# A change to a kernel

A Trainium2 kernel in raw Bass. Each change is traced through the code before it is run; then its result is given, and at the end why.

## The inputs

From the reference program:

~~~python
kernel_name = 'mk_flamingo_gated_d2_seqx_r8_d9e3c0'
~~~

The reference program's inputs, by name, type and shape:

~~~text
x: float32 [4, 256, 128]
ctx_1024: float32 [4, 256, 128]
g_xattn: float32 [2]
g_ffn: float32 [2]
L0_xattn_W_q: float32 [128, 128]
L0_xattn_W_k: float32 [128, 128]
L0_xattn_W_v: float32 [128, 128]
L0_xattn_b_v: float32 [128]
L0_xattn_W_o: float32 [128, 128]
L0_xattn_b_o: float32 [128]
L0_ffn_A: float32 [6, 100, 16]
L0_ffn_B: float32 [6, 16, 128]
L0_ffn_w_gate: float32 [128, 6]
L0_ffn_wt_w: float32 [128, 128]
L0_ffn_wt_b: float32 [128]
L0_ffn_wd_w: float32 [128, 128]
L0_ffn_wd_b: float32 [128]
L0_ffn_scale: float32 [1]
L1_xattn_Wq: float32 [128, 512]
L1_xattn_Wk: float32 [128, 512]
L1_xattn_Wv: float32 [128, 512]
L1_xattn_Wo: float32 [512, 128]
L1_xattn_bo: float32 [128]
L1_ffn_W1: float32 [8, 128, 512]
L1_ffn_b1: float32 [8, 512]
L1_ffn_W2: float32 [8, 512, 128]
L1_ffn_b2: float32 [8, 128]
L1_ffn_Wr: float32 [128, 8]
L1_ffn_br: float32 [8]
L1_ffn_gamma: float32 [128]
L1_ffn_beta: float32 [128]
~~~

## The kernel

This version passes the check below. Parts that the changes do not touch are left out, as marked.

~~~python
from contextlib import ExitStack
import concourse.bass as bass
from concourse import mybir
B, S, D = 4, 256, 128
P = 128
NT = B * S // P
H0, D0 = 16, 8
NX, NL, NR = 6, 100, 16
EL, ELT = 120, 5
H1, D1 = 8, 64
NE, F = 8, 512
FT = F // P
# ... lines 13 to 16 left out
BIG = 1.0e30
EPS_LN = 1e-5
EPS_LOG = 1.1920928955078125e-07
V_G, V_BO0, V_BO1, V_WDB, V_GAM, V_BET, V_BR, V_SC = 0, 4, 132, 260, 388, 516, 644, 652
NVEC = 653
C_ID, C_MASK, C_L0, C_W6, C_IOTA = 0, 128, 384, 389, 395
NCONST = 403
E0 = 17
# ... lines 25 to 65 stand in the diff
    fp32, bf16, u32 = mybir.dt.float32, mybir.dt.bfloat16, mybir.dt.uint32
    ALU = mybir.AluOpType
    ACT = mybir.ActivationFunctionType
# ... lines 69 to 75 stand in the diff
            return ctx.enter_context(nc.sbuf_tensor(name, shape, dt))
        def sem(name):
            return ctx.enter_context(nc.semaphore(name))
        W0 = sb("W0", [P, 3, P])
        WO0 = sb("WO0", [P, P])
        AB = sb("AB", [NR, NX * (NL + P)])
        WTD = sb("WTD", [P, 2, P])
        TG = sb("TG", [P, 606])
# ... lines 84 to 89 left out
        CST = sb("CST", [P, NCONST])
        ident = CST[:, C_ID:C_ID + P]
# ... lines 92 to 96 left out
        X = sb("X", [P, NT, D])
        XH = sb("XH", [P, NT, D])
        XT = sb("XT", [P, B * S])
        CT = sb("CT", [P, B * S])
        ST = sb("ST", [P, NT, 6])
        MV = sb("MV", [P, NT, 2])
        VE = sb("VE", [P, NT])
        RS = sb("RS", [P, NT])
# ... lines 105 to 108 left out
        BIGF = QK[:, :, :, :].rearrange("p a b n -> p (a b n)").bitcast(fp32)
        PARTS = sb("PARTS", [P, 2, 12, S], bf16)
        VA = sb("VA", [P, NT, H0, 32])
        PT0 = sb("PT0", [P, 3, 4, 384])
        VAF = VA[:, :, :, :].rearrange("p a b c -> p (a b c)")
# ... lines 114 to 119 left out
        OTS = PARTF[:, 0:1024].rearrange("p (a n) -> p a n", a=2)
        RC0 = sb("RC0", [P, 2, 8])
        OD = sb("OD", [P, 2, 2, P])
        ODT = sb("ODT", [P, 2, S])
        VT = sb("VT", [P, NX * NL])
        VP = sb("VP", [EL, ELT, P])
# ... lines 126 to 133 stand in the diff
        RM0 = sb("RM0", [P, NT])
        PTE = VAF[0:EL, 2048:3328].rearrange("p (a t n) -> p a t n", a=2, t=ELT)
        DL = BIGF[:, 10240:10752].rearrange("p (a n) -> p a n", a=2)
        WS = BIGF[:, 10752:11008]
        CE = VAF[:, 3328:3584]
        ZE = VAF[:, 3584:3840]
        LNV = VAF[:, 3840:4096]
        KT1 = sb("KT1", [P, 4, B * S])
        V1 = sb("V1", [P, NT, F])
        QT1 = VAF[:, 0:2048].rearrange("p (c h s) -> p c h s", c=4, h=2)
        OT1 = PT0F[:, 0:2048].rearrange("p (a c s) -> p a c s", a=2, c=4)
        PR = BIGF[:, 0:3072].rearrange("p (a h i j) -> p a h i j", a=3, h=2, i=2)
# ... lines 146 to 150 left out
        SM1 = sb("SM1", [P, 2, 4])
        RC1 = sb("RC1", [P, 2, 4])
# ... lines 153 to 172 left out
        def banks(k, n=512):
            return PSF[:, 512 * k:512 * k + n]
        misc = banks(7)
        d_x = [sem(f"d_x_{i}") for i in range(2)]
        d_c, d_ctx, d_w0, d_vec = map(sem, ("d_c", "d_ctx", "d_w0", "d_vec"))
        d_w1, d_ab, d_late = map(sem, ("d_w1", "d_ab", "d_late"))
        s_cst, s_tanh, s_qz = map(sem, ("s_cst", "s_tanh", "s_qz"))
        s_xbo = sem("s_xbo")
        s_mv, s_rstd, s_xh, s_xt = map(sem, ("s_mv", "s_rstd", "s_xh", "s_xt"))
        s_mp7, s_mc7 = sem("s_misc_full"), sem("s_misc_free")
        s_qk, s_hi, s_res, s_parts = map(sem, ("s_qk", "s_hi", "s_res", "s_parts"))
        s_v0p, s_v0, s_va0 = sem("s_v0p"), sem("s_v0"), sem("s_va0")
        d_one, s_zero, s_one = sem("d_one"), sem("s_zero"), sem("s_one")
        d_scr = [sem(f"d_scr_{b}") for b in range(B)]
        d_qk = [sem(f"d_qk_{b}") for b in range(B)]
        d_shift = [sem(f"d_shift_{b}") for b in range(B)]
# ... lines 189 to 194 stand in the diff
        s_lg, s_te, s_pe, s_pte, s_ptec, s_acc, s_dl = map(
            sem, ("s_lg", "s_te", "s_pe", "s_pte", "s_ptec", "s_acc", "s_dl"))
        s_ce, s_cg, s_ln, s_ws = map(sem, ("s_ce", "s_cg", "s_ln", "s_ws"))
        s_s1, s_nm1, s_e1, s_p1, s_t1, s_pt1a, s_pt1d, s_av1, s_ot1 = map(
            sem, ("s_s1", "s_nm1", "s_e1", "s_p1", "s_t1", "s_pt1a", "s_pt1d", "s_av1", "s_ot1"))
        s_q1, s_lgr, s_er, s_idx, s_dd, s_e2, s_oh, s_oht, s_b1s = map(
            sem, ("s_q1", "s_lgr", "s_er", "s_idx", "s_dd", "s_e2", "s_oh", "s_oht", "s_b1s"))
        d_w12 = [sem(f"d_w12_{b}") for b in range(B)]
        s_h, s_g, s_y, s_yc, s_fin, d_out = map(sem, ("s_h", "s_g", "s_y", "s_yc", "s_fin", "d_out"))
        c_dve, c_act, c_pool = sem("c_dve"), sem("c_act"), sem("c_pool")
        def chain(eng, s):
            count = [0]
            def link(ins):
                count[0] += 1
                ins.then_inc(s, 1)
                eng.wait_ge(s, count[0])
            return link
        block = ctx.enter_context(nc.Block())
        @block.sync
        def _(sp):
# ... lines 215 to 222 left out
            sp.dma_start(TG[:, 300:306], wgate).then_inc(d_ab, 16)
# ... lines 224 to 234 left out
            for b in range(B):
# ... lines 236 to 238 left out
                if b == 0:
                    sp.wait_ge(s_one, 1)
                    sp.wait_ge(s_zero, B)
                    sp.dma_start(QK[KR:KR + 2, 1, :, :].rearrange("p b (h t) -> p (b h) t", t=S),
                                 ONE[:, :].unsqueeze(1).to_broadcast([2, B * H0, S])).then_inc(d_one, 16)
            sp.dma_start(WO0[:, :], wo0).then_inc(d_late, 16)
            sp.dma_start(WO1[:, :, :], wo1).then_inc(d_late, 16)
# ... lines 246 to 265 left out
        def _(pool):
            link = chain(pool, c_pool)
            g_ = nc.gpsimd
            g_.memset(HALF[:, :], -0.5)
            g_.memset(ONE[:, :], 1.0).then_inc(s_one, 1)
            def zero_qk(b):
                w = H0 * S // 2
                g_.memset(QKZ[:, :, b * w:(b + 1) * w], 0.0).then_inc(s_zero, 1)
            def rstd(n):
                b = n % B
                pool.wait_ge(s_mv, n + 1)
                link(g_.tensor_scalar_add(VE[:, 2 * b:2 * b + 2], MV[:, 2 * b:2 * b + 2, 1], EPS_LN))
                g_.tensor_tensor(RS[:, 2 * b:2 * b + 2], VE[:, 2 * b:2 * b + 2], HALF[:, :],
                                 ALU.pow).then_inc(s_rstd, 1)
            def add_bias(n, off):
                b = n % B
                xs = X[:, 2 * b:2 * b + 2, :]
                g_.tensor_tensor(xs, xs, VEC[:, off:off + D].unsqueeze(1).to_broadcast([P, 2, D]),
                                 ALU.add).then_inc(s_xbo, 1)
# ... lines 285 to 291 left out
            for off, gate in ((V_BO0, 0), (V_BO1, 1), (V_BET, 3)):
                g_.tensor_tensor(VEC[:, off:off + D], VEC[:, off:off + D],
                                 TG4[:, gate:gate + 1].to_broadcast([P, D]), ALU.mult)
            link(g_.tensor_tensor(GT[:, :], VEC[:, V_GAM:V_GAM + D],
                                  TG4[:, 3:4].to_broadcast([P, D]), ALU.mult))
            pool.wait_ge(s_xh, B)
            for b in range(B):
                add_bias(b, V_BO0)
            def mask0(n):
                pool.wait_ge(s_p0, n + 1)
                pt = PT0[:, n % 3]
                g_.affine_select(out=pt[:, :, 0:128], in_=pt[:, :, 0:128], compare_op=ALU.is_gt, fill=0.0,
                                 base=1, pattern=[[0, 4], [126, 128]], channel_multiplier=-127)
# ... lines 305 to 320 stand in the diff
                                         ALU.add).then_inc(s_ws, 1)
                        rstd(2 * B + b)
                    if kind == "wo1":
                        rstd(3 * B + b)
                    if kind == "ln" and ev[1] >= 2:
                        pool.wait_ge(s_xh, ev[1] * B + b + 1)
                        add_bias((ev[1] - 1) * B + b, {2: V_BO1, 3: V_BET}[ev[1]])
                    if kind == "fin":
                        rstd(4 * B + b)
        @block.scalar
        def _(act):
            a = nc.scalar
            act.dma_start(CST[:, :], consts).then_inc(d_c, 16)
            act.dma_start(VEC[:, :], vecs.partition_broadcast(P)).then_inc(d_vec, 16)
            def wait_misc(*use):
                act.wait_ge(s_mp7, MISC[use] + 1)
            def copy_xT(layer, b):
                wait_misc("xT", layer, b)
                kw = {"accum_out": MS[:, b:b + 1]} if layer == 3 else {}
                a.activation(XT[:, b * S:(b + 1) * S], misc[:, 0:S], ACT.Identity, **kw).then_inc(s_xt, 1)
# ... lines 341 to 345 left out
            a.activation(MSKB[:, :, :], CST[:, C_MASK:C_MASK + 2 * P].rearrange("p (a b) -> p a b", a=2),
# ... lines 347 to 359 left out
            a.activation(TG[:, 0:300], banks(0, 300), ACT.Copy)
            a.activation(TG[:, 306:606], banks(1, 300), ACT.Copy).then_inc(s_tokc, 1)
# ... lines 362 to 366 left out
            for t in range(ELT):
                a.activation(VP[:, t, :], banks(0, 640)[0:EL, t * P:(t + 1) * P], ACT.Copy,
                             scale=CST[0:EL, C_L0 + t:C_L0 + t + 1]).then_inc(s_vpc, 1)
# ... lines 370 to 381 left out
            for b in range(B):
# ... lines 383 to 387 left out
                a.activation(MT[:, b % 2, :], misc[0:32, 0:128].bitcast(bf16), ACT.Copy).then_inc(s_mt, 1)
# ... lines 389 to 407 left out
            def exps1(n):
                act.wait_ge(s_nm1, n + 1)
                for h in range(2):
                    for it in range(2):
                        last = a.activation(PR[:, n % 3, h, it, :],
                                            banks(2 * (n % 2) + h)[:, it * S:(it + 1) * S], ACT.Exp,
                                            scale=D1 ** -0.5, bias=NM1[:, n % 2, 2 * h + it:2 * h + it + 1],
                                            accum_out=SM1[:, n % 2, 2 * h + it:2 * h + it + 1])
# ... lines 416 to 433 left out
            def event(ev):
                kind, b = ev[0], ev[-1]
                if kind == "oT":
                    wait_misc("oT", b)
                    a.activation(ODT[:, b % 2, :], misc[:, 0:S], ACT.Identity, bias=COL[:, 0:1]).then_inc(s_odt, 1)
                if kind == "xT":
                    copy_xT(ev[1], b)
                if kind == "exp0":
                    act.wait_ge(s_dl, 2 * b + 2)
                    a.activation(CE[:, :], DL[:, b % 2, :], ACT.Exp, scale=VEC[:, V_SC:V_SC + 1]).then_inc(s_ce, 1)
                if kind == "log0":
                    act.wait_ge(s_cg, b + 1)
                    if b >= 1:
                        act.wait_ge(s_ws, b)
                    a.activation(LNV[:, :], CE[:, :], ACT.Ln).then_inc(s_ln, 1)
                if kind == "q":
                    _, b, j = ev
                    if b == 0 and j == 0:
                        act.wait_ge(s_qz, 1)
                    wait_misc("q", b, j)
                    for h in range(2):
                        rows = slice(64 * h, 64 * h + 64)
                        last = a.activation(QT1[rows, 2 * j:2 * j + 2, h, :],
                                            misc[rows].rearrange("p (c t) -> p c t", c=2), ACT.Copy)
                    last.then_inc(s_q1, 1)
                if kind == "r1b":
                    act.wait_ge(s_lgr, b + 1)
                    a.activation(ER[:, b, :], LG[:, b, :], ACT.Exp, bias=MR[:, b:b + 1],
                                 accum_out=SR[:, b:b + 1]).then_inc(s_er, 1)
                if kind == "r1c":
                    act.wait_ge(s_dd, b + 1)
                    a.activation(E2[:, b:b + 1], DD[:, b:b + 1], ACT.Exp).then_inc(s_e2, 1)
# ... lines 466 to 471 stand in the diff
                    exps_te(g - E0)
                n = g - A1
                if 2 <= n < 4 * B + 2:
                    probs1(n - 2)
                if 0 <= n < 4 * B:
                    exps1(n)
                if n >= 4 and n % 2 == 0 and n < 4 * B + 4:
# ... lines 479 to 485 stand in the diff
            v = nc.vector
            link = chain(dve, c_dve)
            def wait_misc(*use):
                dve.wait_ge(s_mp7, MISC[use] + 1)
            def stats(src):
# ... lines 491 to 493 left out
                link(last)
# ... lines 495 to 499 left out
            def apply_norm(layer, b):
                dve.wait_ge(s_rstd, B * layer + b + 1)
                for t in (2 * b, 2 * b + 1):
                    last = v.tensor_scalar(XH[:, t, :], X[:, t, :], MV[:, t, 0:1], RS[:, t:t + 1],
                                           ALU.subtract, ALU.mult)
# ... lines 505 to 513 left out
            for b in range(B):
# ... lines 515 to 519 left out
                v.tensor_copy(pt[:, 3:6:2], pt[:, 0:1].to_broadcast([P, 2, S]))
                v.tensor_copy(pt[:, 7:9], pt[:, 6:7].to_broadcast([P, 2, S]))
                dve.wait_ge(s_res, b + 1)
                link(v.tensor_copy(pt[:, 1:10:8], res))
                v.tensor_tensor(pt[:, 2:12:9], res, pt[:, 1:10:8], ALU.subtract)
                v.tensor_copy(pt[:, 4:11:6], pt[:, 1:10:8]).then_inc(s_parts, 1)
            for b in range(B):
                for u in range(6):
# ... lines 528 to 533 left out
                    v.tensor_reduce(dst, banks(2 * (n % 2), 1024).rearrange("p (h j) -> p h j", j=w),
                                    AXX, ALU.max, negate=True).then_inc(s_mx0, 1)
                dve.wait_ge(s_mx0, 6 * b + 6)
                link(v.tensor_copy(MP[:, b, :, 0, :], MX0[:, b]))
# ... lines 538 to 541 left out
            def heads_norm(pp):
# ... lines 543 to 545 left out
                link(v.reciprocal(RC0[:, :, :], z[:, :, :, 8]))
                v.tensor_tensor(OD[:, b % 2, :, 64 * half:64 * half + 64].rearrange("p i (h d) -> p i h d", h=8),
                                z[:, :, :, 0:8], RC0[:, :, :].unsqueeze(3).to_broadcast([P, 2, 8, 8]),
                                ALU.mult).then_inc(s_od, 1)
            def add_wo(use, b, gate, off, nbias):
# ... lines 551 to 553 left out
                ins = v.scalar_tensor_tensor(xs, misc[:, off:off + S], TG4[:, gate:gate + 1], xs, ALU.mult, ALU.add)
                ins.then_inc(s_mc7, 1)
                dve.wait_ge(s_mc7, READ[(use, b)])
                stats(x_tiles(b))
            def prepare_te(n):
                k = n % 2
# ... lines 560 to 573 stand in the diff
                                SH6[:, k, :].rearrange("p (a e) -> p a e", a=2).unsqueeze(3).to_broadcast(
                                    [P, 2, 3, NL]), ALU.subtract).then_inc(s_te, 1)
            def finish_te(n):
                dve.wait_ge(s_acc, n + 1)
                if n >= 4:
                    dve.wait_ge(s_ce, n // 2 - 1)
                dl = DL[:, (n // 2) % 2, (n % 2) * D:(n % 2 + 1) * D]
                acc = banks(6)
                v.reciprocal(RM0[:, n:n + 1], SM0[:, n:n + 1])
                link(v.tensor_tensor(dl, acc[:, D:2 * D], VEC[:, V_WDB:V_WDB + D], ALU.add))
                v.scalar_tensor_tensor(dl, acc[:, 0:D], RM0[:, n:n + 1], dl, ALU.mult, ALU.add).then_inc(s_dl, 1)
            def maxima1(n):
                k = n % 2
                dve.wait_ge(s_s1, n + 1)
                link(v.tensor_reduce(MX1[:, k, :], banks(2 * k, 1024).rearrange("p (c j) -> p c j", j=S),
                                     AXX, ALU.max, negate=True))
                v.tensor_scalar(NM1[:, k, :], MX1[:, k, :], D1 ** -0.5, None, ALU.mult).then_inc(s_nm1, 1)
# ... lines 591 to 601 stand in the diff
                v.tensor_copy(PT1[:, n % 3, 0].rearrange("p j i -> p (j i)"), banks(4)).then_inc(s_pt1d, 1)
            def event(ev):
                kind, b = ev[0], ev[-1]
                xs = X[:, 2 * b:2 * b + 2, :]
                if kind == "wo0":
                    add_wo("wo0", b, 0, S, b + 1)
                if kind == "wo1":
# ... lines 609 to 618 stand in the diff
                    link(v.scalar_tensor_tensor(xf, WS[:, :], TG4[:, 2:3], xf, ALU.mult, ALU.add))
                    stats(x_tiles(b))
                if kind == "r1":
                    wait_misc("r1", b)
                    v.scalar_tensor_tensor(LG[:, b, :], misc[:, 0:NE], 1.0 / S, VEC[:, V_BR:V_BR + NE],
                                           ALU.mult, ALU.add).then_inc(s_mc7, 1)
                    dve.wait_ge(s_mc7, READ[("r1", b)])
                    v.tensor_reduce(MR[:, b:b + 1], LG[:, b, :], AXX, ALU.max, negate=True).then_inc(s_lgr, 1)
                if kind == "r1b":
                    dve.wait_ge(s_er, b + 1)
                    link(v.reciprocal(RR[:, b:b + 1], SR[:, b:b + 1]))
                    link(v.tensor_scalar(RW[:, b, :], ER[:, b, :], RR[:, b:b + 1], None, ALU.mult))
                    link(v.max(TOP[:, b, :], RW[:, b, :]))
# ... lines 632 to 634 left out
                    link(v.tensor_copy(IDF[:, b, :], IDX[:, b, :]))
                    for k in range(2):
                        v.tensor_scalar(OH[:, b, k, :], CST[:, C_IOTA:C_IOTA + NE], IDF[:, b, k:k + 1], None,
                                        ALU.is_equal)
                if kind == "r1c":
                    dve.wait_ge(s_e2, b + 1)
                    link(v.tensor_scalar(DEN[:, b:b + 1], E2[:, b:b + 1], 1.0, None, ALU.add))
                    link(v.reciprocal(WK[:, b, 0:1], DEN[:, b:b + 1]))
                    link(v.tensor_tensor(WK[:, b, 1:2], E2[:, b:b + 1], WK[:, b, 0:1], ALU.mult))
                    link(v.tensor_scalar(OH[:, b, 2, :], OH[:, b, 0, :], WK[:, b, 0:1], None, ALU.mult))
                    v.scalar_tensor_tensor(OH[:, b, 2, :], OH[:, b, 1, :], WK[:, b, 1:2], OH[:, b, 2, :],
                                           ALU.mult, ALU.add).then_inc(s_oh, 1)
                if kind == "r2":
                    wait_misc("r2", b)
                    v.tensor_copy(OHT[:, b].rearrange("e k p -> e (k p)"), misc[0:NE, 0:3 * P]).then_inc(s_oht, 1)
                if kind == "r3":
                    wait_misc("r3", b)
                    v.tensor_copy(B1S[:, b].rearrange("p f k -> p (f k)"), misc[:, 0:2 * FT]).then_inc(s_b1s, 1)
                yb = Y[:, b % 2, :]
                if kind == "base":
                    wait_misc("base", b)
                    v.tensor_tensor(yb, misc[:, 0:S], XH[:, 2 * b:2 * b + 2, :].rearrange("p t d -> p (t d)"),
                                    ALU.add).then_inc(s_mc7, 1)
                if kind == "fin":
                    dve.wait_ge(s_mc7, READ[("base", b)])
                    dve.wait_ge(s_y, 2 * b + 2)
                    ps = banks(4 + b % 2)
                    link(v.scalar_tensor_tensor(yb, ps[:, 0:S], WK[:, b, 0:1], yb, ALU.mult, ALU.add))
                    v.scalar_tensor_tensor(yb, ps[:, S:2 * S], WK[:, b, 1:2], yb, ALU.mult, ALU.add).then_inc(s_yc, 1)
                    dve.wait_ge(s_yc, b + 1)
                    stats((b, (yb[:, 0:D], yb[:, D:2 * D])))
                if kind == "out":
                    dve.wait_ge(s_rstd, 4 * B + b + 1)
                    for t in range(2):
                        last = v.tensor_scalar(yb[:, t * D:(t + 1) * D], yb[:, t * D:(t + 1) * D],
                                               MV[:, 2 * b + t, 0:1], RS[:, 2 * b + t:2 * b + t + 1],
                                               ALU.subtract, ALU.mult)
                    link(last)
                    y3 = yb.rearrange("p (t d) -> p t d", t=2)
                    link(v.tensor_tensor(y3, y3, GT[:, :].unsqueeze(1).to_broadcast([P, 2, D]), ALU.mult))
                    dve.wait_ge(s_xbo, 2 * B + b + 1)
                    v.tensor_tensor(xs, y3, xs, ALU.add).then_inc(s_fin, 1)
            for g in range(STEPS):
                if g >= 3 and g % 2 == 1 and (g - 3) // 2 < 2 * B:
                    heads_out((g - 3) // 2)
                if g >= 4 and g % 2 == 0 and (g - 4) // 2 < 2 * B:
                    heads_norm((g - 4) // 2)
                if E0 + 4 <= g < E0 + 4 + NT:
                    finish_te(g - E0 - 4)
# ... lines 684 to 696 stand in the diff
            mm = nc.tensor.matmul
            ORDER = misc_uses()
            def take_misc(*use):
                i = MISC[use]
                if i == 0:
                    return
                last = ORDER[i - 1]
                kind, b = last[0], last[-1]
                if kind == "xT":
                    pe.wait_ge(s_xt, B * last[1] + b + 1)
                elif kind == "mT":
                    pe.wait_ge(s_mt, b + 1)
                elif kind == "oT":
                    pe.wait_ge(s_odt, b + 1)
                elif kind == "q":
                    pe.wait_ge(s_q1, 2 * last[1] + last[2] + 1)
                elif kind == "r2":
                    pe.wait_ge(s_oht, b + 1)
                elif kind == "r3":
                    pe.wait_ge(s_b1s, b + 1)
                else:
                    pe.wait_ge(s_mc7, READ[last])
            def transpose_x(layer, b):
                take_misc("xT", layer, b)
                pe.wait_ge(s_xh, B * layer + b + 1)
                for t in range(2):
                    last = nc.tensor.transpose(misc[:, t * P:(t + 1) * P], XH[:, 2 * b + t, :], ident)
                last.then_inc(s_mp7, 1)
            pe.wait_ge(d_c, 16)
            for b in range(B):
# ... lines 727 to 734 left out
                mm(bank[:, S:2 * S], W0[:, 1, :], CT[:, cols], start=True, stop=True)
                pe.wait_ge(s_xt, b + 1)
                mm(bank[:, 0:S], W0[:, 0, :], XT[:, cols], start=True, stop=True).then_inc(s_qk, 1)
                if b >= 1:
                    pe.wait_ge(s_v0, b)
                for t in range(2):
                    last = mm(banks(6)[:, t * P:(t + 1) * P], CT[:, b * S + t * P:b * S + (t + 1) * P],
# ... lines 742 to 744 left out
            for e in range(NX):
                last = mm(banks(e // 3)[:, (e % 3) * NL:(e % 3 + 1) * NL],
                          AB[:, NX * NL + e * P:NX * NL + (e + 1) * P], AB[:, e * NL:(e + 1) * NL],
# ... lines 748 to 750 left out
            for a in range(2):
                last = mm(banks(2 + a)[:, 0:300], WTD[:, 0, :], TG[:, 306 * a:306 * a + 300], start=True, stop=True)
            last.then_inc(s_vt, 1)
            pe.wait_ge(s_vtc, 1)
            for t in range(ELT):
                last = mm(banks(0, 640)[0:EL, t * P:(t + 1) * P], VT[:, t * EL:(t + 1) * EL], WTD[:, 1, :],
                          start=True, stop=True)
            last.then_inc(s_vp, 1)
            def kv(m):
# ... lines 760 to 770 left out
                if j < 2:
                    for c in range(2):
                        last = mm(bank[:, c * S:(c + 1) * S], W1[:, 1, (2 * j + c) * P:(2 * j + c + 1) * P],
                                  CT[:, b * S:(b + 1) * S], start=True, stop=True)
                else:
                    t = 2 * b + j - 2
                    last = mm(bank, CT[:, t * P:(t + 1) * P], W1[:, 2, :], start=True, stop=True)
                last.then_inc(s_k1, 1)
            def scores0(b, u):
# ... lines 780 to 782 left out
                for c in range(2):
                    bank = banks(2 * (n % 2) + c)
                    if u < 4:
                        view = bank.rearrange("p (h j) -> p h j", h=2)
                        mm(view[:, :, P:2 * P], IDB[:, :], MSKB[:, 1:2, :].to_broadcast([P, 2, P]),
                           start=True, stop=False, skip_group_check=True)
                        for g in range(2):
                            h = 4 * u + 2 * c + g
                            last = mm(view[:, g, :], QKh[0:KZ, 0, b, h, P:2 * P], QKh[0:KZ, 1, b, h, :],
                                      start=False, stop=True, skip_group_check=True)
                    else:
                        view = bank.rearrange("p (h j) -> p h j", h=4)
                        mm(view, IDB[:, :], MSKB[:, 0:1, :].to_broadcast([P, 4, P]),
                           start=True, stop=False, skip_group_check=True)
                        for g in range(4):
                            h = 8 * (u - 4) + 4 * c + g
                            last = mm(view[:, g, :], QKh[0:KZ, 0, b, h, 0:P], QKh[0:KZ, 1, b, h, 0:P],
                                      start=False, stop=True, skip_group_check=True)
                last.then_inc(s_s0, 1)
            def transpose_max(b):
                take_misc("mT", b)
                pe.wait_ge(s_mparts, b + 1)
                out16 = misc[0:32, 0:128].bitcast(bf16)
                for it in range(2):
                    last = nc.tensor.transpose(out16[:, it * P:(it + 1) * P],
                                               MP[:, b, it].rearrange("p k h -> p (k h)"), IDB[:, :])
# ... lines 809 to 821 left out
            def scores0T(n):
# ... lines 823 to 831 left out
                for g in range(4):
                    h = 4 * hg + g
                    last = mm(banks(2 * (n % 2), 1024)[:, g * S:(g + 1) * S], QKh[0:KZ, 1, b, h, 0:P],
# ... lines 835 to 838 left out
                for g in range(4):
                    h = 4 * hg + g
                    last = mm(banks(4)[:, g * P:(g + 1) * P], QKh[0:KZ, 1, b, h, P:2 * P],
                              QKh[0:KZ, 0, b, h, P:2 * P], start=True, stop=True)
                last.then_inc(s_stb, 1)
            def outputs0(n):
# ... lines 845 to 852 left out
                for jt in range(2):
                    for g in range(4):
                        rows = slice(32 * g, 32 * g + 32)
                        src = PT0[:, n % 3, g, 0:256] if jt == 0 else PT0[:, n % 3, g, 256:384]
                        last = mm(banks(5)[rows, half + jt * P:half + S], VA[:, 2 * b + jt, 4 * hg + g, :], src,
                                  start=(jt == 0), stop=(jt == 1), skip_group_check=True)
                last.then_inc(s_av0, 1)
            def transpose_heads(pp):
# ... lines 861 to 863 left out
                for it in range(2):
                    for q in range(2):
                        last = nc.tensor.transpose(banks(6)[:, (2 * it + q) * P:(2 * it + q + 1) * P],
                                                   OTS[:, pp % 2, q * S + it * P:q * S + (it + 1) * P], ident)
                last.then_inc(s_ott, 1)
            def logits(n):
                if n == 0:
                    pe.wait_ge(s_p0, 4 * B)
                if n >= 2:
# ... lines 873 to 880 stand in the diff
                    pe.wait_ge(s_ots, 2 * B)
                else:
                    pe.wait_ge(s_ptec, n)
                for t in range(ELT):
                    last = nc.tensor.transpose(banks(4, 640)[0:EL, t * P:(t + 1) * P],
                                               TE[:, n % 3, t * EL:(t + 1) * EL], ident)
                last.then_inc(s_pte, 1)
            def values(n):
# ... lines 889 to 893 left out
                mm(acc[:, D:2 * D], XT[:, n * P:(n + 1) * P], WTD[:, 1, :], start=True, stop=True)
                pe.wait_ge(s_ptec, n + 1)
                for t in range(ELT):
                    last = mm(acc[:, 0:D], PTE[:, n % 2, t, :], VP[:, t, :], start=(t == 0),
                              stop=(t == ELT - 1), skip_group_check=True)
                last.then_inc(s_acc, 1)
            def scores1(n):
                b, c = divmod(n, 4)
                pe.wait_ge(s_q1, 2 * b + c // 2 + 1)
                if n == 0:
                    pe.wait_ge(s_te, NT)
                if n >= 2:
                    pe.wait_ge(s_e1, n - 1)
                for h in range(2):
                    for it in range(2):
                        last = mm(banks(2 * (n % 2) + h)[:, it * S:(it + 1) * S],
                                  QT1[:, c, h, it * P:(it + 1) * P], KT1[:, c, b * S:(b + 1) * S],
                                  start=True, stop=True)
# ... lines 912 to 917 stand in the diff
                    pe.wait_ge(s_pt1a, n)
                    pe.wait_ge(s_pt1d, n)
                for h in range(2):
                    for jt in range(2):
                        for it in range(2):
                            last = nc.tensor.transpose(
                                banks(4 + h)[:, jt * S + it * P:jt * S + (it + 1) * P],
                                PR[:, n % 3, h, it, jt * P:(jt + 1) * P], ident)
                last.then_inc(s_t1, 1)
            def outputs1(n):
                b, c = divmod(n, 4)
                if n == 0:
                    pe.wait_ge(s_dl, NT)
# ... lines 931 to 934 left out
                for jt in range(2):
                    for h in range(2):
                        rows = slice(64 * h, 64 * h + 64)
                        last = mm(banks(6)[rows, (n % 2) * S:(n % 2 + 1) * S],
# ... lines 939 to 941 left out
            def hidden(m):
                b, k = divmod(m, 2)
                if k == 0:
                    pe.wait_ge(d_w12[b], 32)
                if m == 0:
                    pe.wait_ge(s_e1, 4 * B)
                if m >= 2:
                    pe.wait_ge(s_g, m - 1)
                for f in range(FT):
                    last = mm(banks(2 * (m % 2), 1024)[:, f * S:(f + 1) * S], W12[:, m, f * P:(f + 1) * P],
                              XT[:, b * S:(b + 1) * S], start=True, stop=True)
                last.then_inc(s_h, 1)
            def expert_out(m):
# ... lines 955 to 961 left out
                for t in range(2):
                    for f in range(FT):
                        last = mm(banks(4 + b % 2)[:, k * S + t * P:k * S + (t + 1) * P],
# ... lines 965 to 967 left out
            def event(ev):
                kind, b = ev[0], ev[-1]
                if kind == "xT":
                    transpose_x(ev[1], b)
                    return
                take_misc(*ev)
                if kind == "oT":
                    pe.wait_ge(s_od, 2 * b + 2)
                    for it in range(2):
                        last = nc.tensor.transpose(misc[:, it * P:(it + 1) * P], OD[:, b % 2, it, :], ident)
                elif kind == "wo0":
                    pe.wait_ge(s_odt, b + 1)
                    if b == 0:
                        pe.wait_ge(d_late, 64)
# ... lines 982 to 987 stand in the diff
                    for c in range(2):
                        last = mm(misc[:, c * S:(c + 1) * S], W1[:, 0, (2 * j + c) * P:(2 * j + c + 1) * P],
                                  XT[:, b * S:(b + 1) * S], start=True, stop=True)
                elif kind == "wo1":
                    pe.wait_ge(s_ot1, 2 * b + 2)
                    for it in range(2):
                        for c in range(4):
                            last = mm(misc[:, it * P:(it + 1) * P], OT1[:, b % 2, c, it * P:(it + 1) * P],
                                      WO1[:, c, :], start=(c == 0), stop=(c == 3))
                elif kind == "r1":
                    pe.wait_ge(s_xt, 3 * B + b + 1)
                    last = mm(misc[:, 0:NE], MS[:, b:b + 1].to_broadcast([P, P]), WR[:, :], start=True, stop=True)
                elif kind == "r2":
                    pe.wait_ge(s_oh, b + 1)
                    for k in range(3):
                        last = nc.tensor.transpose(misc[0:NE, k * P:(k + 1) * P], OH[:, b, k, :], ident)
                elif kind == "r3":
                    pe.wait_ge(s_oht, b + 1)
                    for f in range(FT):
                        last = mm(misc[:, 2 * f:2 * f + 2], B12[:, f * P:(f + 1) * P], OHT[:, b, 0:2, 0],
                                  start=True, stop=True)
                elif kind == "base":
                    pe.wait_ge(s_oht, b + 1)
                    for t in range(2):
# ... lines 1012 to 1046 stand in the diff
    import concourse.bacc as bacc
    from concourse.bass_utils import run_bass_kernel_spmd
    i = {k: np.asarray(v) for k, v in inputs.items()}
    cat = np.concatenate
    fp = np.float32
    c = np.zeros((P, NCONST), fp)
    c[:, C_ID:C_ID + P] = np.eye(P, dtype=fp)
    row, col = np.mgrid[0:P, 0:P]
    for it in range(2):
        keep = (col < row) | ((row == 0) & (col == 0) & (it == 0))
        c[:, C_MASK + it * P:C_MASK + (it + 1) * P] = np.where(keep, fp(0), fp(-BIG))
    flat = np.arange(EL)[:, None] + EL * np.arange(ELT)[None, :]
    c[:EL, C_L0:C_L0 + ELT] = (flat % NL != 0).astype(fp)
    c[:, C_W6:C_W6 + 6] = np.arange(NX, 0, -1, dtype=fp)
    c[:, C_IOTA:C_IOTA + NE] = np.arange(NE, dtype=fp)
    by_feature = lambda w: w.reshape(D, H0, D0).transpose(0, 2, 1).reshape(D, D)
    arrays = {
# ... lines 1064 to 1066 left out
        "wo0": i["L0_xattn_W_o"],
        "ab": cat([i["L0_ffn_A"].transpose(2, 0, 1).reshape(NR, NX * NL),
                   i["L0_ffn_B"].transpose(1, 0, 2).reshape(NR, NX * D)], 1),
# ... lines 1070 to 1076 left out
        "wo1": i["L1_xattn_Wo"].reshape(4, P, D).transpose(1, 0, 2),
# ... lines 1078 to 1095 left out
~~~

## The check

Each version is built for the chip and then run in the instruction-level simulator with its race detector on. The run must end, and the outputs must be finite and agree with the reference within bounds. A version can fail by a data race, a semaphore race, a deadlock, NaN or inf, wrong values, a read of memory that it has not written, or a refusal by the build. The simulator fills memory that was never written with NaN and refuses most reads of bytes that still belong to an earlier tile.

## Change 1, to the kernel above

~~~diff
--- before.py
+++ after.py
@@ -25,41 +25,42 @@
 A1 = E0 + 10
 M1 = A1 + 17
 STEPS = M1 + 2 * B + 2
-ON_PE = ("oT", "wo0", "xT", "q", "wo1", "r1", "r2", "r3", "base")
-def events(g):
+ON_PE = ("oT", "wo0", "xT", "gate", "q", "wo1", "r1", "r2", "r3", "base")
+def events(g, late):
     at = []
     def put(step, *ev):
-        if step == g:
+        if step == g + 0.5 * late:
             at.append(ev)
     for b in range(B):
         put(M1 + 1 + 2 * b, "base", b)
     for b in range(B):
         put(4 * b + 7, "oT", b)
-        put(4 * b + 8, "wo0", b)
-        put(4 * b + 9, "ln", 1, b)
-        put(4 * b + 10, "xT", 1, b)
+        put(4 * b + 7.5, "wo0", b)
+        put(4 * b + 8.5, "ln", 1, b)
+        put(4 * b + 9, "xT", 1, b)
+        put(4 * b + 9.5, "gate", b)
     for b in range(B):
-        put(E0 + 2 * b + 5, "exp0", b)
-        put(E0 + 2 * b + 6, "log0", b)
-        put(E0 + 2 * b + 7, "ln", 2, b)
+        put(E0 + 2 * b + 5.5, "exp0", b)
+        put(E0 + 2 * b + 6.5, "log0", b)
+        put(E0 + 2 * b + 7.5, "ln", 2, b)
         put(E0 + 2 * b + 8, "xT", 2, b)
     for b in range(B):
-        for j in range(2):
-            put(A1 + 4 * b - 2 + j, "q", b, j)
+        put(A1 + 4 * b - 2, "q", b, 0)
+        put(A1 + 4 * b - (1 if b == 0 else 0), "q", b, 1)
     for b in range(B):
-        steps = {0: (7, 8, 9, 10, 11, 12, 13, 14), 1: (11, 12, 13, 14, 15, 16, 17, 18),
-                 2: (14, 15, 15, 16, 16, 16, 17, 18), 3: (18, 19, 19, 20, 20, 20, 21, 22)}[b]
+        steps = {B - 2: (1, 1.5, 2, 2.5, 2.5, 2.5, 3, 3.5),
+                 B - 1: (1, 1.5, 1.5, 2, 2, 2, 2.5, 3.5)}.get(b, (0, 1, 1.5, 2.5, 3, 4, 4.5, 7.5))
         for step, ev in zip(steps, (("wo1", b), ("ln", 3, b), ("xT", 3, b), ("r1", b), ("r1b", b),
                                     ("r1c", b), ("r2", b), ("r3", b))):
-            put(A1 + step, *ev)
+            put(A1 + 4 * b + {B - 2: 6, B - 1: 6}.get(b, 7) + step, *ev)
     for b in range(B):
-        put(M1 + 2 + 2 * b, "fin", b)
-        put(M1 + 3 + 2 * b, "out", b)
+        put(M1 + 2.5 + 2 * b, "fin", b)
+        put(M1 + 3.5 + 2 * b, "out", b)
     return at
 def misc_uses():
     uses = [("xT", 0, b) for b in range(B)] + [("mT", b) for b in range(B)]
     for g in range(STEPS):
-        uses += [ev for ev in events(g) if ev[0] in ON_PE]
+        uses += [ev for late in (0, 1) for ev in events(g, late) if ev[0] in ON_PE]
     return uses
 def build_program(nc, x, ctxT, w0, wo0, ab, wtd, wgate, vecs, cols, w1, wo1, wr, b12, w12, consts,
                   out, qk_scr, m_scr):
@@ -69,7 +70,7 @@
     AXX = mybir.AxisListType.X
     MISC = {u: i for i, u in enumerate(misc_uses())}
     READ = {u: i + 1 for i, u in enumerate(
-        [u for u in misc_uses() if u[0] in ("wo0", "wo1", "r1", "base")])}
+        [u for u in misc_uses() if u[0] in ("wo0", "gate", "wo1", "r1", "base")])}
     ctx = ExitStack()
     with ctx:
         def sb(name, shape, dt=fp32):
@@ -126,8 +127,7 @@
         MX6 = sb("MX6", [P, 2, 6])
         GM = sb("GM", [P, 2])
         T1 = sb("T1", [P, 2, 6])
-        T2 = sb("T2", [P, 2])
-        NB6 = sb("NB6", [P, 2, 6])
+        NB6 = sb("NB6", [P, B, 2, 6])
         SH6 = sb("SH6", [P, 2, 6])
         TE = BIGF[:, 8192:9992].rearrange("p (a n) -> p a n", a=3)
         SM0 = sb("SM0", [P, NT])
@@ -189,6 +189,7 @@
         s_s0, s_mx0, s_mparts, s_mt = map(sem, ("s_s0", "s_mx0", "s_mparts", "s_mt"))
         d_mscr = sem("d_mscr")
         s_tok, s_tokc, s_vt, s_vtc, s_vp, s_vpc = map(sem, ("s_tok", "s_tokc", "s_vt", "s_vtc", "s_vp", "s_vpc"))
+        s_rc1, s_p1p = sem("s_rc1"), sem("s_p1p")
         s_k1, s_k1c = sem("s_k1"), sem("s_k1c")
         s_sta, s_stb, s_p0, s_pm, s_av0, s_ots, s_ott, s_od, s_odt = map(
             sem, ("s_sta", "s_stb", "s_p0", "s_pm", "s_av0", "s_ots", "s_ott", "s_od", "s_odt"))
@@ -305,16 +306,27 @@
                 g_.affine_select(out=pt[:, :, 256:384], in_=pt[:, :, 256:384], compare_op=ALU.is_gt,
                                  fill=0.0, base=0, pattern=[[0, 4], [1, 128]],
                                  channel_multiplier=-1).then_inc(s_pm, 1)
+            def normalise1(n):
+                pool.wait_ge(s_rc1, n + 1)
+                pr = PR[:, n % 3, 1]
+                g_.tensor_tensor(pr, pr, RC1[:, n % 2, 2:4].unsqueeze(2).to_broadcast([P, 2, S]),
+                                 ALU.mult).then_inc(s_p1p, 1)
             for g in range(STEPS):
                 if g < 4 * B:
                     mask0(g)
                 if g == E0 + 5:
                     pool.wait_ge(s_av0, 4 * B)
                     g_.memset(VAF[:, 0:2048], 0.0).then_inc(s_qz, 1)
-                for ev in events(g):
+                if 1 <= g - A1 < 4 * B + 1:
+                    normalise1(g - A1 - 1)
+                for ev in events(g, 0) + events(g, 1):
                     kind, b = ev[0], ev[-1]
                     if kind == "wo0":
                         rstd(B + b)
+                    if kind == "exp0":
+                        pool.wait_ge(s_ce, b + 1)
+                        link(g_.tensor_scalar(ZE[:, :], CE[:, :], 0.0, EPS_LOG, ALU.is_equal, ALU.mult))
+                        g_.tensor_tensor(CE[:, :], CE[:, :], ZE[:, :], ALU.add).then_inc(s_cg, 1)
                     if kind == "log0":
                         pool.wait_ge(s_ln, b + 1)
                         g_.tensor_tensor(WS, XH[:, 2 * b:2 * b + 2, :].rearrange("p t d -> p (t d)"), LNV,
@@ -466,6 +478,8 @@
             for g in range(STEPS):
                 if g < 4 * B:
                     exps0(g)
+                for ev in events(g, 0):
+                    event(ev)
                 if E0 + 2 <= g < E0 + 2 + NT:
                     probs_te(g - E0 - 2)
                 if E0 <= g < E0 + NT:
@@ -479,7 +493,7 @@
                     outs1((n - 4) // 2)
                 if M1 <= g < M1 + 2 * B:
                     gelu(g - M1)
-                for ev in events(g):
+                for ev in events(g, 1):
                     event(ev)
         @block.vector
         def _(dve):
@@ -560,14 +574,8 @@
                 dve.wait_ge(s_lg, n + 1)
                 lg = banks(2 * k, 1024).rearrange("p (a c) -> p a c", a=2)[:, :, 0:300].rearrange(
                     "p a (e l) -> p a e l", e=3)
-                gate = banks(2 * k)[:, 300:306]
-                link(v.tensor_reduce(GM[:, k:k + 1], gate, AXX, ALU.max))
-                v.scalar_tensor_tensor(T1[:, k, :], gate, GM[:, k:k + 1], CST[:, C_W6:C_W6 + 6],
-                                       ALU.is_ge, ALU.mult)
                 link(v.tensor_reduce(MX6[:, k, :], lg, AXX, ALU.max))
-                link(v.tensor_reduce(T2[:, k:k + 1], T1[:, k, :], AXX, ALU.max))
-                link(v.tensor_scalar(NB6[:, k, :], T1[:, k, :], T2[:, k:k + 1], BIG, ALU.is_lt, ALU.mult))
-                link(v.tensor_tensor(SH6[:, k, :], MX6[:, k, :], NB6[:, k, :], ALU.add))
+                link(v.tensor_tensor(SH6[:, k, :], MX6[:, k, :], NB6[:, n // 2, k, :], ALU.add))
                 if n >= 3:
                     dve.wait_ge(s_pte, n - 2)
                 v.tensor_tensor(TE[:, n % 3, :].rearrange("p (a e l) -> p a e l", a=2, e=3), lg,
@@ -591,11 +599,11 @@
             def normalise1(n):
                 k = n % 2
                 dve.wait_ge(s_e1, n + 1)
-                link(v.reciprocal(RC1[:, k, :], SM1[:, k, :]))
-                for h in range(2):
-                    for it in range(2):
-                        pr = PR[:, n % 3, h, it, :]
-                        last = v.tensor_scalar(pr, pr, RC1[:, k, 2 * h + it:2 * h + it + 1], None, ALU.mult)
+                v.reciprocal(RC1[:, k, :], SM1[:, k, :]).then_inc(s_rc1, 1)
+                dve.wait_ge(s_rc1, n + 1)
+                for it in range(2):
+                    pr = PR[:, n % 3, 0, it, :]
+                    last = v.tensor_scalar(pr, pr, RC1[:, k, it:it + 1], None, ALU.mult)
                 last.then_inc(s_p1, 1)
             def probs1(n):
                 dve.wait_ge(s_t1, n + 1)
@@ -609,10 +617,20 @@
                     add_wo("wo1", b, 1, 0, B + b + 1)
                 if kind == "ln":
                     apply_norm(ev[1], b)
-                if kind == "exp0":
-                    dve.wait_ge(s_ce, b + 1)
-                    link(v.tensor_scalar(ZE[:, :], CE[:, :], 0.0, EPS_LOG, ALU.is_equal, ALU.mult))
-                    v.tensor_tensor(CE[:, :], CE[:, :], ZE[:, :], ALU.add).then_inc(s_cg, 1)
+                if kind == "gate":
+                    wait_misc("gate", b)
+                    gate = misc[:, 0:12].rearrange("p (t e) -> p t e", t=2)
+                    v.tensor_copy(T1[:, :, :], gate).then_inc(s_mc7, 1)
+                    dve.wait_ge(s_mc7, READ[("gate", b)])
+                    link(v.tensor_reduce(GM[:, :], T1[:, :, :], AXX, ALU.max))
+                    link(v.tensor_tensor(T1[:, :, :], T1[:, :, :], GM[:, :].unsqueeze(2).to_broadcast([P, 2, 6]),
+                                         ALU.is_ge))
+                    link(v.tensor_tensor(T1[:, :, :], T1[:, :, :],
+                                         CST[:, C_W6:C_W6 + 6].unsqueeze(1).to_broadcast([P, 2, 6]), ALU.mult))
+                    link(v.tensor_reduce(GM[:, :], T1[:, :, :], AXX, ALU.max))
+                    link(v.tensor_tensor(T1[:, :, :], T1[:, :, :], GM[:, :].unsqueeze(2).to_broadcast([P, 2, 6]),
+                                         ALU.is_lt))
+                    link(v.tensor_scalar(NB6[:, b, :, :], T1[:, :, :], BIG, None, ALU.mult))
                 if kind == "log0":
                     dve.wait_ge(s_ws, b + 1)
                     xf = xs.rearrange("p t d -> p (t d)")
@@ -684,13 +702,15 @@
                 if E0 <= g < E0 + NT:
                     prepare_te(g - E0)
                 n = g - A1
+                if 0 <= n < 4 * B:
+                    maxima1(n)
+                for ev in events(g, 0):
+                    event(ev)
                 if 1 <= n < 4 * B + 1:
                     normalise1(n - 1)
-                if 0 <= n < 4 * B:
-                    maxima1(n)
                 if 2 <= n < 4 * B + 2:
                     probs1(n - 2)
-                for ev in events(g):
+                for ev in events(g, 1):
                     event(ev)
         @block.tensor
         def _(pe):
@@ -873,8 +893,8 @@
                     pe.wait_ge(s_te, n - 1)
                 pe.wait_ge(s_xt, B + n // 2 + 1)
                 xt = XT[:, n * P:(n + 1) * P]
-                mm(banks(2 * (n % 2))[:, 0:306], xt, TG[:, 0:306], start=True, stop=True)
-                mm(banks(2 * (n % 2) + 1)[:, 0:300], xt, TG[:, 306:606], start=True, stop=True).then_inc(s_lg, 1)
+                mm(banks(2 * (n % 2), 300), xt, TG[:, 0:300], start=True, stop=True)
+                mm(banks(2 * (n % 2) + 1, 300), xt, TG[:, 306:606], start=True, stop=True).then_inc(s_lg, 1)
             def transpose_te(n):
                 pe.wait_ge(s_pe, n + 1)
                 if n == 0:
@@ -912,6 +932,7 @@
                 last.then_inc(s_s1, 1)
             def transpose_p(n):
                 pe.wait_ge(s_p1, n + 1)
+                pe.wait_ge(s_p1p, n + 1)
                 if n == 0:
                     pe.wait_ge(s_ptec, NT)
                 else:
@@ -982,6 +1003,11 @@
                     for it in range(2):
                         last = mm(misc[:, S + it * P:S + (it + 1) * P], ODT[:, b % 2, it * P:(it + 1) * P],
                                   WO0[:, :], start=True, stop=True)
+                elif kind == "gate":
+                    pe.wait_ge(s_xt, B + b + 1)
+                    for t in range(2):
+                        last = mm(misc[:, t * NX:(t + 1) * NX], XT[:, b * S + t * P:b * S + (t + 1) * P],
+                                  TG[:, 300:306], start=True, stop=True)
                 elif kind == "q":
                     b, j = ev[1], ev[2]
                     pe.wait_ge(s_xt, 2 * B + b + 1)
@@ -1012,35 +1038,34 @@
                         last = mm(misc[:, t * P:(t + 1) * P], OHT[:, b, 2, :], B12[:, F:F + P], start=True, stop=True)
                 last.then_inc(s_mp7, 1)
             for g in range(STEPS):
+                n = g - A1
                 if g < 4 * B:
                     scores0T(g)
+                if E0 <= g < E0 + NT:
+                    logits(g - E0)
+                if 0 <= n < 4 * B:
+                    scores1(n)
+                if M1 <= g < M1 + 2 * B:
+                    hidden(g - M1)
+                for ev in events(g, 0):
+                    if ev[0] in ON_PE:
+                        event(ev)
                 if 2 <= g < 4 * B + 2:
                     outputs0(g - 2)
                 if g >= 4 and g % 2 == 0 and (g - 4) // 2 < 2 * B:
                     transpose_heads((g - 4) // 2)
-                if E0 <= g < E0 + NT:
-                    logits(g - E0)
                 if E0 + 2 <= g < E0 + 2 + NT:
                     transpose_te(g - E0 - 2)
                 if E0 + 3 <= g < E0 + 3 + NT:
                     values(g - E0 - 3)
-                n = g - A1
-                if 0 <= n < 4 * B:
-                    scores1(n)
                 if 2 <= n < 4 * B + 2:
                     transpose_p(n - 2)
                 if 3 <= n < 4 * B + 3:
                     outputs1(n - 3)
-                if M1 <= g < M1 + 2 * B:
-                    hidden(g - M1)
-                products = [ev for ev in events(g) if ev[0] in ON_PE]
-                for ev in products:
-                    if ev[0] == "base":
-                        event(ev)
                 if M1 + 1 <= g < M1 + 1 + 2 * B:
                     expert_out(g - M1 - 1)
-                for ev in products:
-                    if ev[0] != "base":
+                for ev in events(g, 1):
+                    if ev[0] in ON_PE:
                         event(ev)
 def kernel(**inputs):
     import numpy as np
~~~

### Trace

1. Hunks, in the diff's order.
 - `events(g, late)`: half steps, new "gate" use of bank 7, new timetables for most kinds. `misc_uses()` runs early then late events.
 - `READ` gains "gate".
 - `NB6` becomes [P, B, 2, 6]; `T2` goes.
 - New semaphores `s_rc1`, `s_p1p`.
 - Pool gains `normalise1` (PR half h=1) and the "exp0" work on CE/ZE.
 - ACT, DVE and PE run early and late events at separate places.
 - `prepare_te` drops the gate arithmetic; DVE gets a "gate" event using T1, GM, NB6.
 - DVE `normalise1` handles only h=0; "exp0" leaves DVE.
 - `logits` writes 300 columns; `transpose_p` also waits `s_p1p`; PE gets the gate matmul and a new order.

2. Constants: E0 = 17, A1 = 27, M1 = 44, STEPS = 54. The last "out" falls at 44+3.5+6 = 53.5, so late in step 53, inside the loop.

3. Gate. Does NB6 exist before its reader? Gate b sits at 9.5, 13.5, 17.5, 21.5; `prepare_te(2b)` sits at 17, 19, 21, 23. Both are on DVE, and the last gate instruction is `link(v.tensor_scalar(NB6[:, b, :, :], ...))`, whose link waits for completion. The matmul waits `s_xt` for B+b+1, and XT layer 1 is copied at 4b+9, early in the same step. T1 is read from `misc` only after `wait_misc("gate", b)`, and `s_mc7` rises once, matching the new READ entry. The T1/GM chain is linked throughout. The PE wait that covers the TG[:, 300:306] load is in omitted lines.

4. `logits`: `banks(2 * (n % 2), 300)` is PSF from 1024*(n%2), width 300, within one 2 KiB bank. The second product goes to the next bank. DVE reads `[:, :, 0:300]` of each. Sizes agree.

5. Split normalisation. Can DVE overwrite RC1[:, n%2] while Pool reads it? DVE `normalise1(n+2)` runs at step A1+n+3, after `probs1(n)` at A1+n+2, which waits `s_t1` for n+1. That comes from `transpose_p(n)`, which waits `s_p1p` for n+1. Pool has then finished with RC1. Pool starts after `s_rc1`, which DVE raises after `s_e1`, so PR is written by then. The halves h=0 and h=1 are disjoint. Closed.

6. Pool "exp0". ACT writes CE at 22.5 and raises `s_ce`; Pool waits b+1, links ZE, adds into CE, raises `s_cg`; ACT "log0" at 23.5 waits `s_cg`. The next CE write, exp0 of b+1, waits for `s_dl` at 2b+4, which DVE raises after its log0 of b has waited for `s_ws`; Pool raises that after its wait for `s_ln`, which ACT's log0 of b raises. All operands are in SBUF, legal for GpSimd. Ordered.

7. Early layers of the timetable. oT at 4b+7 needs `s_od` 2b+2 from `heads_norm(2b+1)` at step 4b+6. wo0 at 4b+7.5, ln 1 at 4b+8.5 and xT 1 at 4b+9 follow the producer chain. Layer 2: log0 at 23.5, ln at 24.5, xT at 25, then q (0,0), also at 25 but put later in the list. q order is 25, 26, 29, 31, 33, 35, 37, 39, so `s_q1` counts in order. No cycle here.

8. Router events. Each kind counts on one semaphore with values taken from b, so does each kind occur in ascending b?
 - b=0, offset A1+7 = 34: wo1 34, ln 35, xT 35.5, r1 36.5, r1b 37, r1c 38, r2 38.5, r3 41.5.
 - b=1, offset A1+4+7 = 38: wo1 38, ln 39, xT 39.5, r1 40.5, r1b 41, r1c 42, r2 42.5, r3 38+7.5 = 45.5.
 - b=2, offset A1+8+6 = 41: wo1 42, ln 42.5, xT 43, r1 43.5, r1b 43.5, r1c 43.5, r2 44, r3 41+3.5 = 44.5.
 - b=3, offset A1+12+6 = 45: wo1 46, ln 46.5, xT 46.5, r1 47, r1b 47, r1c 47, r2 47.5, r3 48.5.
 Every kind ascends except r3, whose order is b = 0 (41.5), 2 (44.5), 1 (45.5), 3 (48.5).

9. What does the swap do to `s_b1s`? The only printed increment is DVE's r3 copy, `v.tensor_copy(B1S[:, b]..., misc[:, 0:2 * FT]).then_inc(s_b1s, 1)`, once per event. After r3 of b=0 it is 1; after r3 of b=2 it is 2. The next use of bank 7 must wait for that read: `take_misc` has `elif kind == "r3": pe.wait_ge(s_b1s, b + 1)`, with b taken from the previous use.

10. Which use follows ("r3", 2)? Late events of step 44 contain only that one. Early events of step 45 hold ("base", 0), since M1+1 = 45. So PE, at `event(("base", 0))`, calls `take_misc`, finds `last` = ("r3", 2) and waits `s_b1s` >= 3. The value can be only 2.

11. Can the third increment arrive otherwise? It belongs to r3 of b=1 at 45.5. DVE's r3 there begins with `wait_misc("r3", b)`, `s_mp7` >= MISC[("r3", 1)] + 1. That needs PE to finish the r3 product of b=1, which PE issues in the late events of step 45, after the blocked base event. DVE is itself stopped earlier, at "base" 0 in its early events of step 45, on `wait_misc("base", 0)`. PE waits for DVE and DVE for PE, on every schedule. In the former timetable both r3 were at A1+18 with b=1 put first, so the count held there.

12. Does something earlier fail with certainty? Steps 3 to 7 found none up to step 44. `s_oht` is raised by r2 at 38.5, 42.5, 44, in ascending order, so ("r2", 2) at 44 finds 3 before r3 of b=2 starts. r3 of b=2 itself passes `take_misc`, and DVE copies it. Rstd and `s_xh` counts also ascend through that point.

13. Weighing: the gate, split normalisation and CE moves are ordered as far as the printed lines show. The reordered r3 of b=2 ahead of b=1 leaves PE waiting for `s_b1s` 3 with 2 reachable, at base 0 in step 45. The forecast is a hang, independent of timing.

Verdict before the run: it deadlocks (chance of passing: 3 in 100).

### Result

The version deadlocked.

~~~text
DeadlockException: Deadlock detected!
simulate(): machine quiescent with 19 timeline(s) still parked — deadlock:
  core 0 I-1667: parked on SemWait { wait: SyncWait { sync_type: semaphore, id: 117, ant_name: Some("s_misc_full"), wait_mode: sem_ge_imm, wait_value: Some(51), wait_reg: None }, receive_overhead_ns: 7 }
  core 0 I-193: parked on SemWait { wait: SyncWait { sync_type: semaphore, id: 188, ant_name: Some("s_idx"), wait_mode: sem_ge_imm, wait_value: Some(4), wait_reg: None }, receive_overhead_ns: 0 }
  core 0 I-3216: parked on SemWait { wait: SyncWait { sync_type: semaphore, id: 193, ant_name: Some("s_b1s"), wait_mode: sem_ge_imm, wait_value: Some(3), wait_reg: None }, receive_overhead_ns: 12 }
  core 0 I-430: parked on SemWait { wait: SyncWait { sync_type: semaphore, id: 113, ant_name: Some("s_mv"), wait_mode: sem_ge_imm, wait_value: Some(16), wait_reg: None }, receive_overhead_ns: 35 }
[cut]
~~~

## Trying a fix

Steps 8 to 11 found this. `s_b1s` parked at 3 is PE in `take_misc` after ("r3", 2); `s_misc_full` at 51 is DVE at ("base", 0), use number 50. The printed list is cut. The repair can run r3 in ascending b; delaying b=2 suffices.

~~~diff
--- before.py
+++ after.py
@@ -49,5 +49,5 @@
         put(A1 + 4 * b - (1 if b == 0 else 0), "q", b, 1)
     for b in range(B):
-        steps = {B - 2: (1, 1.5, 2, 2.5, 2.5, 2.5, 3, 3.5),
+        steps = {B - 2: (1, 1.5, 2, 2.5, 2.5, 2.5, 3, 4.5),
                  B - 1: (1, 1.5, 1.5, 2, 2, 2, 2.5, 3.5)}.get(b, (0, 1, 1.5, 2.5, 3, 4, 4.5, 7.5))
         for step, ev in zip(steps, (("wo1", b), ("ln", 3, b), ("xT", 3, b), ("r1", b), ("r1b", b),
~~~

The r3 events now fall at 41.5, 45.5, 45.5 and 48.5; at 45.5 the loop puts b=1 first. Each `s_b1s` count is therefore reached before bank 7 is reused, and ("base", 0) follows ("r3", 0) and the r2 of b=2. The gelu of b=2 starts at step 48, still later. The left-out waits of `gelu` and `expert_out`, and any fault in the tail of steps 46 to 53 that the hang hid, remain the risk. Chance of passing: 84 in 100.

The patched version passed the check.

The run confirms that r3 in ascending b removes the hang, and no second fault showed; the patched version was not run on a chip. The patch cures the fault, since the count that PE waits for now comes from products issued earlier. It gives up one step of earliness for r3 of b=2 and keeps the rest of the change. Moving r3 of b=1 to 44.5, or earlier but after its r2 at 42.5, would also make the order ascend. Ascending order is not the only possible repair: `take_misc` could wait for the position of the r3 use among all r3 uses, as `READ` does for other kinds, provided that any left-out wait on `s_b1s` is changed to match.

## Why change 1 failed

The deciding rule is the kernel's own count: in `take_misc`, `b + 1` stands for the r3 copies done so far, which holds only while r3 runs in ascending b. The earlier kernel placed r3 of b=1 and b=2 both at A1+18 with b=1 put first, and that protected the count. A chip would hang too: the wait cannot be met, and the Trainium skill's page on debugging hangs names unsatisfiable semaphore waits as a cause.

The trace in hindsight. Steps 8 to 11 decided it, and recounting gives the same times. Step 3 left PE's wait for the load of `TG[:, 300:306]` to omitted lines. The patched version keeps the gate, split normalisation and CE changes, and passes, which settles that doubt for the simulator only; on a chip they are not run.

To carry over. When a timetable of events that raise one counter is rearranged and waits compare that counter with b + 1, list each kind's times over all b, half steps included. Check that they never descend, and that events at equal times are put in ascending b.
